# Rescheduling the second and third tower layers of the next-to-last batch tile, with a new PSUM placement for their accumulators

A Trainium2 kernel in raw Bass, reviewed for correctness before it was run.

## The reference

~~~python
import numpy as np
import jax
import jax.numpy as jnp
def _softmax(x, axis=-1):
    return jax.nn.softmax(x, axis=axis)
def _gelu(x):
    return jax.nn.gelu(x, approximate=True)
def _silu(x):
    return jax.nn.silu(x)
def _sigmoid(x):
    return jax.nn.sigmoid(x)
def _layernorm(x, axis=-1, eps=1e-05):
    m = jnp.mean(x, axis=axis, keepdims=True)
    v = jnp.var(x, axis=axis, keepdims=True)
    return (x - m) / jnp.sqrt(v + eps)
def _scatter_add(tgt, idx, src, axis=0):
    return tgt.at[idx].add(src)
def _segment_sum(src, seg, n):
    return jax.ops.segment_sum(src, seg, n)
kernel_name = 'mk_dlrm_tower_d1_rec_r8_7f0ed8'
def setup_inputs(seed: int=0):
    np.random.seed(seed)
    _w = jnp.asarray
    def _rec_inputs():
        import jax
        import jax.numpy as jnp
        _tk = jax.random.key(seed)
        ids = jnp.stack([jax.random.randint(jax.random.fold_in(_tk, 200 + f), (512,), 0, v, jnp.int32) for f, v in enumerate([1000, 1250, 12500, 125000, 1250, 1000, 1250, 1000, 1250, 12500, 1250, 1250, 1250, 1000, 12500, 1000, 12500, 1250, 12500, 1000, 1000, 1000, 1000, 12500, 1250, 1250])], axis=1)
        tbl_0 = 0.05 * jax.random.normal(jax.random.fold_in(_tk, 500 + 0), (1000, 128), jnp.float32)
        tbl_1 = 0.05 * jax.random.normal(jax.random.fold_in(_tk, 500 + 1), (1250, 128), jnp.float32)
        tbl_2 = 0.05 * jax.random.normal(jax.random.fold_in(_tk, 500 + 2), (12500, 128), jnp.float32)
        tbl_3 = 0.05 * jax.random.normal(jax.random.fold_in(_tk, 500 + 3), (125000, 128), jnp.float32)
        tbl_4 = 0.05 * jax.random.normal(jax.random.fold_in(_tk, 500 + 4), (1250, 128), jnp.float32)
        tbl_5 = 0.05 * jax.random.normal(jax.random.fold_in(_tk, 500 + 5), (1000, 128), jnp.float32)
        tbl_6 = 0.05 * jax.random.normal(jax.random.fold_in(_tk, 500 + 6), (1250, 128), jnp.float32)
        tbl_7 = 0.05 * jax.random.normal(jax.random.fold_in(_tk, 500 + 7), (1000, 128), jnp.float32)
        tbl_8 = 0.05 * jax.random.normal(jax.random.fold_in(_tk, 500 + 8), (1250, 128), jnp.float32)
        tbl_9 = 0.05 * jax.random.normal(jax.random.fold_in(_tk, 500 + 9), (12500, 128), jnp.float32)
        tbl_10 = 0.05 * jax.random.normal(jax.random.fold_in(_tk, 500 + 10), (1250, 128), jnp.float32)
        tbl_11 = 0.05 * jax.random.normal(jax.random.fold_in(_tk, 500 + 11), (1250, 128), jnp.float32)
        tbl_12 = 0.05 * jax.random.normal(jax.random.fold_in(_tk, 500 + 12), (1250, 128), jnp.float32)
        tbl_13 = 0.05 * jax.random.normal(jax.random.fold_in(_tk, 500 + 13), (1000, 128), jnp.float32)
        tbl_14 = 0.05 * jax.random.normal(jax.random.fold_in(_tk, 500 + 14), (12500, 128), jnp.float32)
        tbl_15 = 0.05 * jax.random.normal(jax.random.fold_in(_tk, 500 + 15), (1000, 128), jnp.float32)
        tbl_16 = 0.05 * jax.random.normal(jax.random.fold_in(_tk, 500 + 16), (12500, 128), jnp.float32)
        tbl_17 = 0.05 * jax.random.normal(jax.random.fold_in(_tk, 500 + 17), (1250, 128), jnp.float32)
        tbl_18 = 0.05 * jax.random.normal(jax.random.fold_in(_tk, 500 + 18), (12500, 128), jnp.float32)
        tbl_19 = 0.05 * jax.random.normal(jax.random.fold_in(_tk, 500 + 19), (1000, 128), jnp.float32)
        tbl_20 = 0.05 * jax.random.normal(jax.random.fold_in(_tk, 500 + 20), (1000, 128), jnp.float32)
        tbl_21 = 0.05 * jax.random.normal(jax.random.fold_in(_tk, 500 + 21), (1000, 128), jnp.float32)
        tbl_22 = 0.05 * jax.random.normal(jax.random.fold_in(_tk, 500 + 22), (1000, 128), jnp.float32)
        tbl_23 = 0.05 * jax.random.normal(jax.random.fold_in(_tk, 500 + 23), (12500, 128), jnp.float32)
        tbl_24 = 0.05 * jax.random.normal(jax.random.fold_in(_tk, 500 + 24), (1250, 128), jnp.float32)
        tbl_25 = 0.05 * jax.random.normal(jax.random.fold_in(_tk, 500 + 25), (1250, 128), jnp.float32)
        _rk = jax.random.fold_in(_tk, 7)
        r_bottom_output = -0.000520686 + 1.00062 * jax.random.normal(jax.random.fold_in(_rk, 101), (512, 128), jnp.float32)
        W_top1 = 0.0456912 * jax.random.normal(jax.random.fold_in(_tk, 801), (479, 512), jnp.float32)
        W_top2 = 0.0441942 * jax.random.normal(jax.random.fold_in(_tk, 802), (512, 256), jnp.float32)
        W_top3 = 0.0625 * jax.random.normal(jax.random.fold_in(_tk, 803), (256, 1), jnp.float32)
        b_top1 = jnp.zeros((512,), jnp.float32)
        b_top2 = jnp.zeros((256,), jnp.float32)
        return (r_bottom_output, ids, tbl_0, tbl_1, tbl_2, tbl_3, tbl_4, tbl_5, tbl_6, tbl_7, tbl_8, tbl_9, tbl_10, tbl_11, tbl_12, tbl_13, tbl_14, tbl_15, tbl_16, tbl_17, tbl_18, tbl_19, tbl_20, tbl_21, tbl_22, tbl_23, tbl_24, tbl_25, W_top1, b_top1, W_top2, b_top2, W_top3)
    r_bottom_output, ids, tbl_0, tbl_1, tbl_2, tbl_3, tbl_4, tbl_5, tbl_6, tbl_7, tbl_8, tbl_9, tbl_10, tbl_11, tbl_12, tbl_13, tbl_14, tbl_15, tbl_16, tbl_17, tbl_18, tbl_19, tbl_20, tbl_21, tbl_22, tbl_23, tbl_24, tbl_25, W_top1, b_top1, W_top2, b_top2, W_top3 = _rec_inputs()
    def _L0_rec_setup():
        import jax, jax.numpy as jnp
        import numpy as np
        NUM_FEATURES = 27
        _TRIU_I, _TRIU_J = np.triu_indices(NUM_FEATURES, k=1)
        key = jax.random.key(seed)
        k1, k2 = jax.random.split(key)
        bottom_output = jax.random.normal(k1, (2048, 128), dtype=jnp.float32)
        embeddings = jax.random.normal(k2, (2048, 26, 128), dtype=jnp.float32)
        return {'bottom_output': bottom_output, 'embeddings': embeddings}
    _L0_rec_all = _L0_rec_setup()
    _L0_rec_in = {k: v for k, v in _L0_rec_all.items() if k in ()}
    del _L0_rec_all
    return {'r_bottom_output': r_bottom_output, 'ids': ids, 'tbl_0': tbl_0, 'tbl_1': tbl_1, 'tbl_2': tbl_2, 'tbl_3': tbl_3, 'tbl_4': tbl_4, 'tbl_5': tbl_5, 'tbl_6': tbl_6, 'tbl_7': tbl_7, 'tbl_8': tbl_8, 'tbl_9': tbl_9, 'tbl_10': tbl_10, 'tbl_11': tbl_11, 'tbl_12': tbl_12, 'tbl_13': tbl_13, 'tbl_14': tbl_14, 'tbl_15': tbl_15, 'tbl_16': tbl_16, 'tbl_17': tbl_17, 'tbl_18': tbl_18, 'tbl_19': tbl_19, 'tbl_20': tbl_20, 'tbl_21': tbl_21, 'tbl_22': tbl_22, 'tbl_23': tbl_23, 'tbl_24': tbl_24, 'tbl_25': tbl_25, 'W_top1': W_top1, 'b_top1': b_top1, 'W_top2': W_top2, 'b_top2': b_top2, 'W_top3': W_top3}
def reference(r_bottom_output, ids, tbl_0, tbl_1, tbl_2, tbl_3, tbl_4, tbl_5, tbl_6, tbl_7, tbl_8, tbl_9, tbl_10, tbl_11, tbl_12, tbl_13, tbl_14, tbl_15, tbl_16, tbl_17, tbl_18, tbl_19, tbl_20, tbl_21, tbl_22, tbl_23, tbl_24, tbl_25, W_top1, b_top1, W_top2, b_top2, W_top3):
    import jax
    import jax.numpy as jnp
    def _L0_rec_ref(bottom_output, embeddings):
        import jax, jax.numpy as jnp
        import numpy as np
        NUM_FEATURES = 27
        _TRIU_I, _TRIU_J = np.triu_indices(NUM_FEATURES, k=1)
        all_emb = jnp.concatenate([bottom_output[:, None, :], embeddings], axis=1)
        gram = jnp.einsum('bfd,bgd->bfg', all_emb, all_emb)
        return gram[:, _TRIU_I, _TRIU_J]
    e = jnp.stack([tbl_0[ids[:, 0]], tbl_1[ids[:, 1]], tbl_2[ids[:, 2]], tbl_3[ids[:, 3]], tbl_4[ids[:, 4]], tbl_5[ids[:, 5]], tbl_6[ids[:, 6]], tbl_7[ids[:, 7]], tbl_8[ids[:, 8]], tbl_9[ids[:, 9]], tbl_10[ids[:, 10]], tbl_11[ids[:, 11]], tbl_12[ids[:, 12]], tbl_13[ids[:, 13]], tbl_14[ids[:, 14]], tbl_15[ids[:, 15]], tbl_16[ids[:, 16]], tbl_17[ids[:, 17]], tbl_18[ids[:, 18]], tbl_19[ids[:, 19]], tbl_20[ids[:, 20]], tbl_21[ids[:, 21]], tbl_22[ids[:, 22]], tbl_23[ids[:, 23]], tbl_24[ids[:, 24]], tbl_25[ids[:, 25]]], axis=1)
    z = _L0_rec_ref(r_bottom_output, e)
    z = z.reshape(z.shape[0], -1)
    h = jnp.concatenate([z, r_bottom_output], axis=1)
    h = jnp.maximum(h @ W_top1 + b_top1, 0.0)
    h = jnp.maximum(h @ W_top2 + b_top2, 0.0)
    y = h @ W_top3
    return y
_drawn_inputs = setup_inputs
def setup_inputs(seed=0):
    import zlib
    import numpy as np
    out = dict(_drawn_inputs(seed))
    spreads = {'b_top1': (0.0, 0.1), 'b_top2': (0.0, 0.1)}
    factors = {}
    for name, (base, spread) in spreads.items():
        noise = np.random.default_rng([zlib.crc32(name.encode()), seed]).standard_normal(out[name].shape)
        drawn = base * np.exp(spread * noise) if base else spread * noise
        out[name] = jnp.asarray(drawn.astype(out[name].dtype))
    for name, factor in factors.items():
        out[name] = (out[name] * factor).astype(out[name].dtype)
    return out
~~~

## The kernel before

This version passed the check below.

~~~python
import concourse.bass as bass
from concourse import mybir
from contextlib import ExitStack
LOOKED_UP = 7
CHUNKS = 8
def split_tables(rows):
    fit = [i for i, n in enumerate(rows) if n == min(rows) and n % CHUNKS == 0 and n // CHUNKS <= 128]
    looked_up = fit[:LOOKED_UP]
    return [i for i in range(len(rows)) if i not in looked_up], looked_up
def dlrm_tower_kernel(nc, r_dram, ids_dram, tables, w1_pairs_dram, w1_bottom_dram, b1_dram, w2_dram, b2_dram,
                      w3_dram, y_dram):
    fp32, fp32r, fp16, i32 = mybir.dt.float32, mybir.dt.float32r, mybir.dt.float16, mybir.dt.int32
    ALU = mybir.AluOpType
    ACT = mybir.ActivationFunctionType
    BATCH, NTAB = ids_dram.shape
    D = r_dram.shape[1]
    NF = NTAB + 1
    GATHERED, LOOKUPS = split_tables([t.shape[0] for t in tables])
    NX = len(LOOKUPS)
    NGF = 1 + len(GATHERED)
    ROWS = tables[LOOKUPS[0]].shape[0]
    RP = ROWS // CHUNKS
    FP = 32
    TB = 128
    TILES = BATCH // TB
    SG = TB // FP
    NQ = TB // SG
    HALF = NF // 2
    KC = HALF + 1
    CH = 3
    KR = KC * NF // CH
    H1 = w1_bottom_dram.shape[1]
    H2 = w2_dram.shape[1]
    O1, O2 = H1 // 128, H2 // 128
    OB = O1 // 2
    GRP = 4
    GROUPS = [list(range(a, min(a + GRP, NGF))) for a in range(0, NGF, GRP)]
    NG = len(GROUPS)
    ALL = [(t, g) for t in range(TILES) for g in range(NG)]
    EARLY = NX
    FILL = 2
    WAKE = [5, 5]
    UQ = 8
    UNITS = NQ // UQ
    BANK = 512
    ctx = ExitStack()
    with ctx:
        def sb(name, shape, dt=fp32):
            return ctx.enter_context(nc.sbuf_tensor(name, shape, dt))
        def sem(name):
            return ctx.enter_context(nc.semaphore(name))
        ids_all = sb("ids_all", [TB, TILES, NTAB], i32)
        ids_half = sb("ids_half", [TB, TILES, NTAB], fp16)
        raw = sb("raw", [TB, TILES, NGF, D])
        feat_t = sb("feat_t", [D, TILES, NQ, SG, FP])
        gram = sb("gram", [128, NQ, KC])
        pairs = sb("pairs", [TB, KC, FP])
        packed = sb("packed", [TB, KC, NF])
        pairs_t = sb("pairs_t", [KR, CH, TB])
        w1_pairs = sb("w1_pairs", [KR, CH, H1])
        w1_bottom = sb("w1_bottom", [D, H1])
        w2 = sb("w2", [128, O1, H2])
        w3 = sb("w3", [128, O2])
        b1 = sb("b1", [128, O1])
        b2 = sb("b2", [128, O2])
        h1 = sb("h1", [128, O1, TB])
        h2 = sb("h2", [128, O2, TB])
        y_row = sb("y_row", [1, BATCH])
        ident = sb("ident", [128, 128])
        ident_half = sb("ident_half", [128, 128], fp16)
        second = sb("second", [128, UQ, HALF], i32)
        row_int = sb("row_int", [RP, CHUNKS], i32)
        row_no = sb("row_no", [RP, CHUNKS])
        last_row_neg = sb("last_row_neg", [RP, 1])
        act_warm = sb("act_warm", [128, 1])
        zeros = sb("zeros", [128, BANK], fp16)
        above = sb("above", [RP, BATCH])
        NSTAGE = 3
        table = [sb(f"table{i}", [RP, CHUNKS * D]) for i in range(NSTAGE)]
        high = [sb(f"high{i}", [RP, CHUNKS * D], fp32r) for i in range(2)]
        low = [sb(f"low{i}", [RP, CHUNKS * D], fp32r) for i in range(2)]
        ids_row = [sb(f"ids_row{i}", [RP, BATCH]) for i in range(2)]
        onehot = [sb(f"onehot{i}", [RP, CHUNKS, BATCH], fp32r) for i in range(2)]
        turn = [ctx.enter_context(nc.psum_tensor(f"turn{i}", [128, BANK], fp32)) for i in range(2)]
        dots = [ctx.enter_context(nc.psum_tensor(f"dots{i}", [128, UQ, 128], fp32)) for i in range(2)]
        acc = [ctx.enter_context(nc.psum_tensor(f"acc{i}", [128, BANK], fp32)) for i in range(2)]
        def bank(i):
            return dots[i][:, 0:BANK // 128, :].rearrange("p a b -> p (a b)")
        ids_in = sem("ids_in")
        bottom_in = sem("bottom_in")
        table_in = [sem(f"table_in{i}") for i in range(NSTAGE)]
        tower_in = sem("tower_in")
        group_in = [sem(f"group_in{t}_{g}") for t, g in ALL]
        pool_set = sem("pool_set")
        ident_ready = sem("ident_ready")
        mask_quadrant = sem("mask_quadrant")
        lookup_consts = sem("lookup_consts")
        zeros_ready = sem("zeros_ready")
        row_no_ready = sem("row_no_ready")
        distance_ready = sem("distance_ready")
        act_columns_ready = sem("act_columns_ready")
        mask_ready = sem("mask_ready")
        padding_ready = sem("padding_ready")
        high_ready = sem("high_ready")
        low_ready = sem("low_ready")
        ids_spread = sem("ids_spread")
        ids_row_ready = sem("ids_row_ready")
        onehot_ready = sem("onehot_ready")
        looked_up = sem("looked_up")
        lookup_copied = sem("lookup_copied")
        turned = sem("turned")
        group_copied = sem("group_copied")
        unit_done = sem("unit_done")
        first_copied = sem("first_copied")
        folded = sem("folded")
        pairs_ready = sem("pairs_ready")
        packed_ready = sem("packed_ready")
        pairs_turned = sem("pairs_turned")
        pairs_t_act = sem("pairs_t_act")
        pairs_t_dve = sem("pairs_t_dve")
        acc1_done = sem("acc1_done")
        h1_act = sem("h1_act")
        h1_dve = sem("h1_dve")
        acc2_done = sem("acc2_done")
        h2_ready = sem("h2_ready")
        y_done = sem("y_done")
        y_ready = sem("y_ready")
        y_out = sem("y_out")
        TOWER = 6 * 16
        def acc2(t, o):
            if t < TILES - 2:
                return dots[o][:, BANK // 128:, :].rearrange("p a b -> p (a b)")[:, 0:TB]
            return turn[o][:, 0:TB]
        def acc3(t):
            return acc2(t, 0)[0:1, :]
        def groups_after(x):
            return range(x - 1, EARLY) if x == NX - 1 else range(max(x - 1, 0), x)
        def groups_beside(t):
            return range(max(EARLY, (t + 1) * NG), min((t + 2) * NG, len(ALL)))
        block = ctx.enter_context(nc.Block())
        @block.sync
        def _(sp):
            def load_table(x):
                source = tables[LOOKUPS[x]].rearrange("(p c) d -> p (c d)", c=CHUNKS)
                sp.dma_start(table[x % NSTAGE][:], source).then_inc(table_in[x % NSTAGE], 16)
            sp.dma_start(ids_all[:], ids_dram.rearrange("(t p) f -> p t f", p=TB)).then_inc(ids_in, 16)
            for x in range(NSTAGE):
                load_table(x)
            sp.dma_start(raw[:, :, 0, :], r_dram.rearrange("(t p) d -> p t d", p=TB)).then_inc(bottom_in, 16)
            for x in range(NSTAGE, NX):
                sp.wait_ge(low_ready, x - NSTAGE + 1)
                load_table(x)
            sp.dma_start(w1_pairs[:], w1_pairs_dram.rearrange("(c k) n -> k c n", c=CH)).then_inc(tower_in, 16)
            sp.dma_start(w1_bottom[:], w1_bottom_dram).then_inc(tower_in, 16)
            sp.dma_start(w2[:], w2_dram.rearrange("(c p) n -> p c n", p=128)).then_inc(tower_in, 16)
            with nc.allow_non_contiguous_dma(reason="one column of a few hundred values, once"):
                sp.dma_start(w3[:], w3_dram.rearrange("(c p) one -> p (c one)", p=128)).then_inc(tower_in, 16)
                sp.dma_start(b1[:], b1_dram.rearrange("(c p) -> p c", p=128)).then_inc(tower_in, 16)
                sp.dma_start(b2[:], b2_dram.rearrange("(c p) -> p c", p=128)).then_inc(tower_in, 16)
            sp.wait_ge(y_ready, TILES)
            sp.dma_start(y_dram, y_row[:]).then_inc(y_out, 16)
            sp.wait_ge(y_out, 16)
        @block.gpsimd
        def _(pool):
            nc.gpsimd.memset(ident[:], 1.0)
            nc.gpsimd.memset(second[0:FP], 1).then_inc(pool_set, 1)
            pool.wait_ge(pool_set, 1)
            nc.gpsimd.affine_select(out=ident[:], in_=ident[:], compare_op=ALU.is_equal, fill=0.0, base=0,
                                    pattern=[[-1, 128]], channel_multiplier=1).then_inc(ident_ready, 1)
            nc.gpsimd.iota(row_int[:], pattern=[[1, CHUNKS]], base=0, channel_multiplier=CHUNKS).then_inc(ident_ready, 1)
            nc.gpsimd.affine_select(out=second[0:FP], in_=second[0:FP], compare_op=ALU.is_gt, fill=0.0, base=0,
                                    pattern=[[0, UQ], [-1, HALF]], channel_multiplier=1).then_inc(pool_set, 1)
            pool.wait_ge(pool_set, 2)
            nc.gpsimd.affine_select(out=second[0:FP], in_=second[0:FP], compare_op=ALU.is_ge, fill=0.0, base=HALF,
                                    pattern=[[0, UQ], [1, HALF]], channel_multiplier=-1).then_inc(mask_quadrant, 1)
            pool.wait_ge(ids_in, 16)
            for k, (t, g) in enumerate(ALL):
                for f in GROUPS[g]:
                    if f > 0:
                        i = GATHERED[f - 1]
                        nc.gpsimd.indirect_dma_start(
                            out=raw[:, t, f, :], out_offset=None, in_=tables[i],
                            in_offset=bass.IndirectOffsetOnAxis(ap=ids_all[:, t, i:i + 1], axis=0),
                        ).then_inc(group_in[k], 16)
        @block.scalar
        def _(act):
            nc.scalar.activation(act_warm[:], nc.const_aps.tensor(0.0, (128, 1)), ACT.Relu)
            def take_high(x):
                act.wait_ge(table_in[x % NSTAGE], 16 * (x // NSTAGE + 1))
                if x >= 2:
                    act.wait_ge(looked_up, x - 1)
                nc.scalar.copy(high[x % 2][:], table[x % NSTAGE][:]).then_inc(high_ready, 1)
            def copy_ids_row(x):
                act.wait_ge(ids_spread, x + 1)
                if x >= 2:
                    act.wait_ge(onehot_ready, (CHUNKS - 1) * (x - 1))
                    act.wait_ge(distance_ready, x - 1)
                nc.scalar.copy(ids_row[x % 2][:], bank(x % 2)[0:RP, :]).then_inc(ids_row_ready, 1)
            def last_columns(x):
                if x == 0:
                    act.wait_ge(row_no_ready, 2)
                if x >= 2:
                    act.wait_ge(looked_up, x - 1)
                if x >= 1:
                    act.wait_ge(act_columns_ready, x)
                act.wait_ge(ids_row_ready, x + 1)
                nc.scalar.activation(above[:], ids_row[x % 2][:], ACT.Abs, bias=last_row_neg[:]).then_inc(distance_ready, 1)
                act.wait_ge(distance_ready, x + 1)
                nc.scalar.activation(onehot[x % 2][:, CHUNKS - 1, :], above[:], ACT.Relu, bias=1.0,
                                     scale=-1.0).then_inc(act_columns_ready, 1)
            def copy_lookup(x):
                act.wait_ge(looked_up, x + 1)
                nc.scalar.copy(feat_t[:, :, :, :, NGF + x].rearrange("d t q s -> d t s q"),
                               acc[x % 2][:].rearrange("d (t s q) -> d t s q", t=TILES, s=SG)).then_inc(lookup_copied, 1)
            def copy_group(k):
                t, g = ALL[k]
                fs = GROUPS[g]
                act.wait_ge(turned, k + 1)
                nc.scalar.copy(feat_t[:, t, :, :, fs[0]:fs[-1] + 1].rearrange("d q s f -> d f s q"),
                               turn[k % 2][:, 0:len(fs) * TB].rearrange("d (f s q) -> d f s q", s=SG, q=NQ),
                               ).then_inc(group_copied, 1)
            def copy_first(t, u):
                act.wait_ge(unit_done, t * UNITS + u + 1)
                for s in range(SG):
                    own = slice(s * FP, (s + 1) * FP)
                    nc.scalar.copy(gram[own, u * UQ:(u + 1) * UQ, :],
                                   dots[u % 2][own, :, s * NF:s * NF + KC]).then_inc(first_copied, 1)
            def relu1(t):
                act.wait_ge(acc1_done, 2 * t + 1)
                for o in range(OB):
                    last = nc.scalar.activation(h1[:, o, :], acc[0][:, o * TB:(o + 1) * TB], ACT.Relu,
                                                bias=b1[:, o:o + 1])
                last.then_inc(h1_act, 1)
            def relu2(t):
                for o in range(O2):
                    act.wait_ge(acc2_done, t * O2 + o + 1)
                    nc.scalar.activation(h2[:, o, :], acc2(t, o), ACT.Relu, bias=b2[:, o:o + 1]).then_inc(h2_ready, 1)
            copy_ids_row(0)
            take_high(0)
            copy_ids_row(1)
            last_columns(0)
            take_high(1)
            for x in range(NX):
                if x + 1 < NX:
                    last_columns(x + 1)
                copy_lookup(x)
                if x + 2 < NX:
                    take_high(x + 2)
                    copy_ids_row(x + 2)
                for k in groups_after(x):
                    copy_group(k)
            act.wait_ge(tower_in, TOWER)
            for t in range(TILES):
                for u in range(UNITS):
                    copy_first(t, u)
                    if t == TILES - 1 and u == 0:
                        relu2(t - 1)
                if 0 < t < TILES - 1:
                    relu2(t - 1)
                if t == 0:
                    for k in groups_beside(t)[:FILL]:
                        copy_group(k)
                act.wait_ge(pairs_turned, 2 * t + 1)
                nc.scalar.copy(pairs_t[:, 0, :], bank(0)[0:KR, 0:TB]).then_inc(pairs_t_act, 1)
                between = groups_beside(t)[FILL if t == 0 else 0:]
                for k in between[:3]:
                    copy_group(k)
                relu1(t)
                for k in between[3:]:
                    copy_group(k)
            relu2(TILES - 1)
        @block.vector
        def _(dve):
            def clear_padding(t):
                nc.vector.memset(feat_t[:, t, :, :, NF:FP], 0.0).then_inc(padding_ready, 1)
            nc.vector.memset(zeros[:], 0.0).then_inc(zeros_ready, 1)
            clear_padding(0)
            clear_padding(1)
            dve.wait_ge(ids_in, 16)
            dve.wait_ge(ident_ready, 2)
            nc.vector.tensor_copy(ids_half[:], ids_all[:])
            nc.vector.tensor_copy(ident_half[:], ident[:]).then_inc(lookup_consts, 1)
            nc.vector.tensor_copy(row_no[:], row_int[:]).then_inc(row_no_ready, 1)
            nc.vector.tensor_scalar(last_row_neg[:], row_int[:, CHUNKS - 1:CHUNKS], -1.0, None,
                                    ALU.mult).then_inc(row_no_ready, 1)
            def take_low(x):
                dve.wait_ge(high_ready, x + 1)
                nc.vector.tensor_tensor(low[x % 2][:], table[x % NSTAGE][:], high[x % 2][:].bitcast(fp32),
                                        ALU.subtract).then_inc(low_ready, 1)
            def columns(x):
                dve.wait_ge(ids_row_ready, x + 1)
                if x == 0:
                    dve.wait_ge(row_no_ready, 1)
                if x >= 2:
                    dve.wait_ge(looked_up, x - 1)
                for c in range(CHUNKS - 1):
                    nc.vector.tensor_scalar(onehot[x % 2][:, c, :], ids_row[x % 2][:], row_no[:, c:c + 1], None,
                                            ALU.is_equal).then_inc(onehot_ready, 1)
            columns(0)
            take_low(0)
            for x in range(1, NX):
                take_low(x)
                columns(x)
            dve.wait_ge(mask_quadrant, 1)
            for s in range(1, SG):
                nc.vector.tensor_copy(second[s * FP:(s + 1) * FP], second[0:FP]).then_inc(mask_ready, 1)
            dve.wait_ge(mask_ready, SG - 1)
            def fold(t, u):
                for s in range(SG):
                    own = slice(s * FP, (s + 1) * FP)
                    dve.wait_ge(first_copied, (t * UNITS + u) * SG + s + 1)
                    last = nc.vector.copy_predicated(gram[own, u * UQ:(u + 1) * UQ, 0:HALF], second[own],
                                                     dots[u % 2][own, :, s * NF + KC:(s + 1) * NF])
                last.then_inc(folded, 1)
            def copy_y(t):
                dve.wait_ge(y_done, t + 1)
                nc.vector.tensor_copy(y_row[:, t * TB:(t + 1) * TB], acc3(t)).then_inc(y_ready, 1)
            dve.wait_ge(tower_in, TOWER)
            for t in range(TILES):
                for u in range(UNITS):
                    fold(t, u)
                    if t == TILES - 1 and u == 1:
                        copy_y(t - 1)
                dve.wait_ge(folded, (t + 1) * UNITS)
                nc.vector.transpose(pairs[:], gram[:].rearrange("p q k -> p k q")).then_inc(pairs_ready, 1)
                dve.wait_ge(pairs_ready, t + 1)
                nc.vector.tensor_copy(packed[:], pairs[:, :, 0:NF]).then_inc(packed_ready, 1)
                dve.wait_ge(pairs_turned, 2 * t + 2)
                nc.vector.tensor_copy(pairs_t[:, 1:, :].rearrange("k c b -> k (c b)"),
                                      bank(1)[0:KR, 0:(CH - 1) * TB]).then_inc(pairs_t_dve, 1)
                if 0 < t < TILES - 1:
                    copy_y(t - 1)
                dve.wait_ge(acc1_done, 2 * t + 2)
                for o in range(OB, O1):
                    at = (o - OB) * TB
                    last = nc.vector.tensor_scalar(h1[:, o, :], acc[1][:, at:at + TB], b1[:, o:o + 1], 0.0,
                                                   ALU.add, ALU.max)
                last.then_inc(h1_dve, 1)
                if t + 2 < TILES:
                    clear_padding(t + 2)
            copy_y(TILES - 1)
        @block.tensor
        def _(pe):
            def spread_ids(x):
                i = LOOKUPS[x]
                if x >= 2:
                    pe.wait_ge(ids_row_ready, x - 1)
                for t in range(TILES):
                    last = nc.tensor.matmul(bank(x % 2)[0:RP, t * TB:(t + 1) * TB],
                                            ids_half[:, t, i:i + 1].broadcast_to((TB, RP)), ident_half[:],
                                            start=True, stop=True)
                last.then_inc(ids_spread, 1)
            def look_up(x):
                if x >= 2:
                    pe.wait_ge(lookup_copied, x - 1)
                def product(c, part, ready):
                    if c == CHUNKS - 1:
                        pe.wait_ge(act_columns_ready, x + 1)
                    else:
                        pe.wait_ge(onehot_ready, x * (CHUNKS - 1) + c + 1)
                    pe.wait_ge(ready, x + 1)
                    return nc.tensor.matmul(acc[x % 2][:], part[x % 2][:, c * D:(c + 1) * D], onehot[x % 2][:, c, :],
                                            start=(c == 0 and part is high), stop=(c == CHUNKS - 1 and part is low))
                if x == 0:
                    for c in range(CHUNKS):
                        product(c, high, high_ready)
                    for c in range(CHUNKS):
                        last = product(c, low, low_ready)
                else:
                    for c in range(CHUNKS):
                        product(c, high, high_ready)
                        last = product(c, low, low_ready)
                last.then_inc(looked_up, 1)
            def turn_group(k):
                t, g = ALL[k]
                pe.wait_ge(group_in[k], 16 * (len(GROUPS[g]) - (g == 0)))
                if k == 0:
                    pe.wait_ge(bottom_in, 16)
                if k >= 2:
                    pe.wait_ge(group_copied, k - 1)
                for i, f in enumerate(GROUPS[g]):
                    last = nc.tensor.transpose(turn[k % 2][:, i * TB:(i + 1) * TB], raw[:, t, f, :], ident[:])
                last.then_inc(turned, 1)
            def gram_unit(t, u):
                if t * UNITS + u >= 2:
                    pe.wait_ge(folded, t * UNITS + u - 1)
                for i in range(UQ):
                    q = u * UQ + i
                    last = nc.tensor.matmul(dots[u % 2][:, i, 0:SG * NF],
                                            feat_t[:, t, q].rearrange("d s f -> d (s f)"),
                                            feat_t[:, t, q, :, 0:NF], start=True, stop=True)
                last.then_inc(unit_done, 1)
            def acc1(o):
                return acc[o // OB][:, (o % OB) * TB:(o % OB + 1) * TB]
            def layer1_bottom(t):
                if t > 0:
                    pe.wait_ge(h1_act, t)
                    pe.wait_ge(h1_dve, t)
                for o in range(O1):
                    nc.tensor.matmul(acc1(o), w1_bottom[:, o * 128:(o + 1) * 128],
                                     feat_t[:, t, :, :, 0].rearrange("d q s -> d s q"),
                                     start=(o % OB == 0), stop=False, skip_group_check=True)
            def layer1_pairs(t, o, chunks):
                pe.wait_ge(pairs_t_act, t + 1)
                if chunks[-1] > 0:
                    pe.wait_ge(pairs_t_dve, t + 1)
                for c in chunks:
                    last = nc.tensor.matmul(acc1(o), w1_pairs[:, c, o * 128:(o + 1) * 128], pairs_t[:, c, :],
                                            start=False, stop=(c == CH - 1), skip_group_check=True)
                if chunks[-1] == CH - 1 and o % OB == OB - 1:
                    last.then_inc(acc1_done, 1)
            def layer2(t):
                if t < TILES - 2:
                    pe.wait_ge(folded, (t + 2) * UNITS - 1)
                else:
                    pe.wait_ge(group_copied, len(ALL))
                if t > 0:
                    pe.wait_ge(y_ready, t)
                pe.wait_ge(h1_act, t + 1)
                for half in range(2):
                    if half == 1:
                        pe.wait_ge(h1_dve, t + 1)
                    for o in range(O2):
                        if half == 0 and o == 1 and t < TILES - 2:
                            pe.wait_ge(folded, (t + 2) * UNITS)
                        for c in range(half * OB, (half + 1) * OB):
                            last = nc.tensor.matmul(acc2(t, o), w2[:, c, o * 128:(o + 1) * 128], h1[:, c, :],
                                                    start=(c == 0), stop=(c == O1 - 1))
                        if half == 1:
                            last.then_inc(acc2_done, 1)
            def layer3(t):
                for c in range(O2):
                    pe.wait_ge(h2_ready, t * O2 + c + 1)
                    last = nc.tensor.matmul(acc3(t), w3[:, c:c + 1], h2[:, c, :], start=(c == 0), stop=(c == O2 - 1))
                last.then_inc(y_done, 1)
            def wake(n):
                for _ in range(n):
                    nc.tensor.matmul(turn[0][:], zeros[:, 0:128], zeros[:], start=True, stop=True)
            pe.wait_ge(zeros_ready, 1)
            wake(WAKE[0])
            pe.wait_ge(lookup_consts, 1)
            for x in range(2):
                spread_ids(x)
            wake(WAKE[1])
            for x in range(NX):
                look_up(x)
                if x + 2 < NX:
                    spread_ids(x + 2)
                for k in groups_after(x):
                    turn_group(k)
            pe.wait_ge(lookup_copied, NX)
            pe.wait_ge(ids_row_ready, NX)
            pe.wait_ge(tower_in, TOWER)
            for t in range(TILES):
                pe.wait_ge(group_copied, (t + 1) * NG)
                pe.wait_ge(padding_ready, t + 1)
                if t > 1:
                    pe.wait_ge(y_ready, t - 1)
                for u in range(UNITS):
                    gram_unit(t, u)
                    if t == TILES - 1 and u == 0:
                        layer2(t - 1)
                    if t == TILES - 1 and u == 1:
                        layer3(t - 1)
                layer1_bottom(t)
                if 0 < t < TILES - 1:
                    layer2(t - 1)
                if t == 0:
                    for k in groups_beside(t)[:FILL]:
                        turn_group(k)
                pe.wait_ge(packed_ready, t + 1)
                pe.wait_ge(folded, (t + 1) * UNITS)
                for c in range(CH):
                    dst = bank(0)[0:KR, 0:TB] if c == 0 else bank(1)[0:KR, (c - 1) * TB:c * TB]
                    last = nc.tensor.transpose(dst, packed[:].rearrange("b k f -> b (k f)")[:, c * KR:(c + 1) * KR],
                                               ident[:])
                    if c != 1:
                        last.then_inc(pairs_turned, 1)
                if 0 < t < TILES - 1:
                    layer3(t - 1)
                between = groups_beside(t)[FILL if t == 0 else 0:]
                for k in between[:2]:
                    turn_group(k)
                for o in range(O1):
                    layer1_pairs(t, o, [0])
                for o in range(O1):
                    layer1_pairs(t, o, range(1, CH))
                    for k in between[2 + o:3 + o]:
                        turn_group(k)
            layer2(TILES - 1)
            layer3(TILES - 1)
def pair_rows(order):
    features = len(order)
    half = features // 2
    rows, places = [], []
    for k in range(half + 1):
        for f in range(features):
            if k < half and k < f <= k + half:
                other = k + half + 1
            elif 1 <= (k - f) % features <= half:
                other = k
            else:
                continue
            a, b = sorted((order[f], order[other]))
            rows.append(a * features - a * (a + 1) // 2 + b - a - 1)
            places.append(k * features + f)
    return rows, places
def kernel(**inputs):
    import numpy as np
    import concourse.bacc as bacc
    from concourse.bass_utils import run_bass_kernel_spmd
    features = np.asarray(inputs["ids"]).shape[1] + 1
    gathered, looked_up = split_tables([np.asarray(inputs[f"tbl_{i}"]).shape[0] for i in range(features - 1)])
    order = [0] + [i + 1 for i in gathered + looked_up]
    n_pairs = features * (features - 1) // 2
    rows, places = pair_rows(order)
    w1 = np.asarray(inputs["W_top1"])
    w1_pairs = np.zeros(((features // 2 + 1) * features, w1.shape[1]), w1.dtype)
    w1_pairs[places] = w1[rows]
    names = ["r_bottom_output", "ids"] + [f"tbl_{i}" for i in range(features - 1)]
    arrays = {n: np.ascontiguousarray(inputs[n]) for n in names}
    arrays["w1_pairs"] = w1_pairs
    arrays["w1_bottom"] = np.ascontiguousarray(w1[n_pairs:])
    for n in ("b_top1", "W_top2", "b_top2", "W_top3"):
        arrays[n] = np.ascontiguousarray(inputs[n])
    nc = bacc.Bacc("TRN2", target_bir_lowering=False, num_devices=1)
    ap = {n: nc.dram_tensor(f"in_{n}", a.shape, mybir.dt.from_np(a.dtype), kind="ExternalInput").ap()
          for n, a in arrays.items()}
    batch = arrays["ids"].shape[0]
    y = nc.dram_tensor("y", (1, batch), mybir.dt.float32, kind="ExternalOutput").ap()
    dlrm_tower_kernel(nc, ap["r_bottom_output"], ap["ids"], [ap[f"tbl_{i}"] for i in range(features - 1)],
                      ap["w1_pairs"], ap["w1_bottom"], ap["b_top1"], ap["W_top2"], ap["b_top2"], ap["W_top3"], y)
    got = run_bass_kernel_spmd(nc, [{f"in_{n}": a for n, a in arrays.items()}], core_ids=[0])
    return got.results[0]["y"].reshape(batch, 1)
~~~

## The change

The second layer of tile `TILES - 2` is cut in two. Its first half runs at the end of that tile's own trip, and its second half runs in the last trip behind `layer1_bottom`. To let the partial sums live across the trip, both output blocks and the third layer's row move into `turn[0]`, while the last feature group is turned through `turn[1]`. This takes the second and third layers out of the middle of the last tile's gram units.

~~~diff
--- before.py
+++ after.py
@@ -129,11 +129,13 @@
         TOWER = 6 * 16
         def acc2(t, o):
             if t < TILES - 2:
                 return dots[o][:, BANK // 128:, :].rearrange("p a b -> p (a b)")[:, 0:TB]
+            if t == TILES - 2:
+                return turn[0][:, o * TB:(o + 1) * TB]
             return turn[o][:, 0:TB]
         def acc3(t):
-            return acc2(t, 0)[0:1, :]
+            return (turn[0][:, O2 * TB:(O2 + 1) * TB] if t == TILES - 2 else acc2(t, 0))[0:1, :]
         def groups_after(x):
             return range(x - 1, EARLY) if x == NX - 1 else range(max(x - 1, 0), x)
         def groups_beside(t):
             return range(max(EARLY, (t + 1) * NG), min((t + 2) * NG, len(ALL)))
@@ -252,11 +254,9 @@
             act.wait_ge(tower_in, TOWER)
             for t in range(TILES):
                 for u in range(UNITS):
                     copy_first(t, u)
-                    if t == TILES - 1 and u == 0:
-                        relu2(t - 1)
-                if 0 < t < TILES - 1:
+                if t > 0:
                     relu2(t - 1)
                 if t == 0:
                     for k in groups_beside(t)[:FILL]:
                         copy_group(k)
@@ -318,18 +318,16 @@
             dve.wait_ge(tower_in, TOWER)
             for t in range(TILES):
                 for u in range(UNITS):
                     fold(t, u)
-                    if t == TILES - 1 and u == 1:
-                        copy_y(t - 1)
                 dve.wait_ge(folded, (t + 1) * UNITS)
                 nc.vector.transpose(pairs[:], gram[:].rearrange("p q k -> p k q")).then_inc(pairs_ready, 1)
                 dve.wait_ge(pairs_ready, t + 1)
                 nc.vector.tensor_copy(packed[:], pairs[:, :, 0:NF]).then_inc(packed_ready, 1)
                 dve.wait_ge(pairs_turned, 2 * t + 2)
                 nc.vector.tensor_copy(pairs_t[:, 1:, :].rearrange("k c b -> k (c b)"),
                                       bank(1)[0:KR, 0:(CH - 1) * TB]).then_inc(pairs_t_dve, 1)
-                if 0 < t < TILES - 1:
+                if t > 0:
                     copy_y(t - 1)
                 dve.wait_ge(acc1_done, 2 * t + 2)
                 for o in range(OB, O1):
                     at = (o - OB) * TB
@@ -408,27 +406,35 @@
                     last = nc.tensor.matmul(acc1(o), w1_pairs[:, c, o * 128:(o + 1) * 128], pairs_t[:, c, :],
                                             start=False, stop=(c == CH - 1), skip_group_check=True)
                 if chunks[-1] == CH - 1 and o % OB == OB - 1:
                     last.then_inc(acc1_done, 1)
-            def layer2(t):
-                if t < TILES - 2:
-                    pe.wait_ge(folded, (t + 2) * UNITS - 1)
-                else:
-                    pe.wait_ge(group_copied, len(ALL))
-                if t > 0:
-                    pe.wait_ge(y_ready, t)
-                pe.wait_ge(h1_act, t + 1)
-                for half in range(2):
-                    if half == 1:
+            def layer2(t, halves=(0, 1)):
+                if 0 in halves:
+                    if t > 0:
+                        pe.wait_ge(y_ready, t)
+                    if t < TILES - 2:
+                        pe.wait_ge(folded, (t + 2) * UNITS - 1)
+                    elif t == TILES - 2:
+                        pe.wait_ge(group_copied, len(ALL) - 1)
+                    else:
+                        pe.wait_ge(group_copied, len(ALL))
+                shared = t == TILES - 2
+                for half in halves:
+                    if half == 0:
+                        pe.wait_ge(h1_act, t + 1)
+                    else:
                         pe.wait_ge(h1_dve, t + 1)
                     for o in range(O2):
                         if half == 0 and o == 1 and t < TILES - 2:
                             pe.wait_ge(folded, (t + 2) * UNITS)
                         for c in range(half * OB, (half + 1) * OB):
                             last = nc.tensor.matmul(acc2(t, o), w2[:, c, o * 128:(o + 1) * 128], h1[:, c, :],
-                                                    start=(c == 0), stop=(c == O1 - 1))
-                        if half == 1:
+                                                    start=(c == 0 and not (shared and o > 0)), stop=(c == O1 - 1),
+                                                    skip_group_check=shared)
+                        if half == 1 and not shared:
                             last.then_inc(acc2_done, 1)
+                if shared and 1 in halves:
+                    last.then_inc(acc2_done, O2)
             def layer3(t):
                 for c in range(O2):
                     pe.wait_ge(h2_ready, t * O2 + c + 1)
                     last = nc.tensor.matmul(acc3(t), w3[:, c:c + 1], h2[:, c, :], start=(c == 0), stop=(c == O2 - 1))
@@ -457,14 +463,12 @@
                 if t > 1:
                     pe.wait_ge(y_ready, t - 1)
                 for u in range(UNITS):
                     gram_unit(t, u)
-                    if t == TILES - 1 and u == 0:
-                        layer2(t - 1)
-                    if t == TILES - 1 and u == 1:
-                        layer3(t - 1)
                 layer1_bottom(t)
-                if 0 < t < TILES - 1:
+                if t == TILES - 1:
+                    layer2(t - 1, [1])
+                elif t > 0:
                     layer2(t - 1)
                 if t == 0:
                     for k in groups_beside(t)[:FILL]:
                         turn_group(k)
@@ -475,9 +479,9 @@
                     last = nc.tensor.transpose(dst, packed[:].rearrange("b k f -> b (k f)")[:, c * KR:(c + 1) * KR],
                                                ident[:])
                     if c != 1:
                         last.then_inc(pairs_turned, 1)
-                if 0 < t < TILES - 1:
+                if t > 0:
                     layer3(t - 1)
                 between = groups_beside(t)[FILL if t == 0 else 0:]
                 for k in between[:2]:
                     turn_group(k)
@@ -485,9 +489,13 @@
                     layer1_pairs(t, o, [0])
                 for o in range(O1):
                     layer1_pairs(t, o, range(1, CH))
                     for k in between[2 + o:3 + o]:
-                        turn_group(k)
+                        if k < len(ALL) - 1:
+                            turn_group(k)
+                if t == TILES - 2:
+                    layer2(t, [0])
+                    turn_group(len(ALL) - 1)
             layer2(TILES - 1)
             layer3(TILES - 1)
 def pair_rows(order):
     features = len(order)
~~~

## The check

The check is the build for the chip, then a run in the instruction-level simulator with its race detector on. The run must end, and the outputs must be finite and agree with the reference within bounds. The ways it can end:

A. it passes
B. a data race: two accesses to the same memory (SBUF, PSUM or DRAM) that nothing orders, a PSUM bank conflict among them
C. a semaphore race: a wait that different increments can meet, or an increment or clear that is not ordered with a wait and can change what the wait sees
D. deadlock or hang: instructions wait on each other for ever, whether the build finds the cycle, the simulator stops, or the run times out
E. NaN or inf turns up in an output or on the way
F. wrong values: finite, but they differ from the reference by more than the check allows
G. a read of memory that was never written or still holds another tile's data, or an access out of bounds
H. the build refuses the kernel: no space, an operand or instruction that the hardware rules do not allow, or a check of the builder such as low-precision accumulation
I. the chip stops the program with an error

## The review, before the run

Sizes: TILES=4, NG=5, so `ALL` has 20 groups. O1=4, O2=2, OB=2, UNITS=4, NX=7. PSUM is full: `turn` has 2 banks, `dots` 4 and `acc` 2.

**Group order, safe.** In trip 2 `between` is 15..19. PE turns 15 and 16, then 17 and 18 inside the `o` loop. Group 19 is skipped by `if k < len(ALL) - 1` and turned once after `layer2(t, [0])`. Group 18 uses `turn[0]`, and `group_copied >= 19` orders its copy before the new sums. Group 19 uses `turn[1]`.

**Accumulation across the trip, safe.** Only o=0, c=0 has `start`. It clears the whole bank's written bits, so o=1, c=0 overwrites its own columns. Nothing else writes `turn[0]` before half 1: `groups_beside(3)` is empty, and the gram, transposes and layer 1 use `dots` and `acc`. Layer 1 already uses this idiom with `skip_group_check`.

**Counts, safe.** `acc2_done` reaches 4 after tiles 0 and 1, jumps to 6 for tile 2, and ends at 8. `relu2(2)` waits for 5 and 6. `h2_ready`, `y_done` and `y_ready` keep their totals. An increment of 2 on a matmul is unusual, since the Trainium skill's overview gives compute semaphores steps of 1; a builder refusal is a small risk.

**Deadlock, none found.** `layer2(2,[0])` needs `y_ready >= 2`, `group_copied >= 19` and `h1_act >= 3`. DVE reaches `copy_y(1)` in trip 2, and ACT reaches `relu1(2)` and `copy_group(18)` without needing group 19. In trip 3 ACT runs `relu2(2)` before its wait on `pairs_turned`, and PE has issued half 1 by then.

**Reuse of h1, h2 and y, safe.** Half 1 precedes `layer1_pairs(3)` on PE, so `acc1_done` orders its reads before `h1` is rewritten. `layer2(3)` waits for `y_ready >= 3` before overwriting `turn[0]`.

**Bank sharing between relu2 and layer3, doubtful.** Formerly `acc2(t, 0)` and `acc2(t, 1)` lay in different banks, and `acc3` reused the o=0 bank. One finished `relu2` was therefore enough before the first layer-3 matmul. For t=2 all three regions now sit in one 2 KiB bank: columns 0–127, 128–255 and 256–383 of `turn[0]`.

Holding `acc2_done` until both blocks finish protects ACT's first read from layer 2. Nothing similar was done for layer 3. `layer3(2)` still runs `pe.wait_ge(h2_ready, t * O2 + c + 1)`, so its c=0 matmul needs only `h2_ready >= 5`. That is the end of `relu2` o=0.

ACT may then still be reading `turn[0][:, 128:256]` for o=1 while PE writes `turn[0][0:1, 256:384]`. The columns are disjoint, but both accesses touch the same bank in partitions 0–31. The Trainium skill's PSUM page counts a tensor write against a scalar read in one bank and quadrant as a collision, whatever the columns.

No other chain orders the two:
- `packed_ready >= 4` and `folded >= 16` come from DVE, which in trip 3 waits for ACT before them only through `first_copied`; those copies precede `relu2(2)`.
- The wait for `h2_ready >= 6` stands after the c=0 matmul.
- ACT's pairs copy follows `relu2(2)`, but PE waits for `pairs_t_act` only after layer 3.

The DVE transpose and packing probably delay PE long enough that the accesses do not overlap in time. That is timing, not a semaphore. The prior kernel keeps cross-engine use of each bank and quadrant ordered throughout, for example `first_copied` per quadrant before each fold. Waiting for `t * O2 + O2` before c=0 would close the gap.

**Numerics and layout, safe.** Products and summation order are unchanged, and `copy_y` reads the row that `layer3` wrote.

Least trusted: the first wait in `layer3` for t = TILES − 2.

A 21%, B 66%, C 2%, D 2%, E 1%, F 2%, G 1%, H 4%, I 1%.

Forecast: B.

## The result

The version failed with a data race.

~~~text
PsumBankConflict: PSUM bank conflict (core 0): PE WRITE(turn0) and the earlier Activation READ(turn0) both use PSUM bank 0, partitions 0-31, and nothing orders them: the earlier instruction is Activation instruction #135 and engine PE is only synchronized with Activation instructions through #134. Two engines may not access one 2048-byte PSUM bank within the same 32-partition quadrant at the same time, reads included and whether or not their bytes overlap (here partitions 0-127 on Activation and 0-0 on PE): the bank is one single-ported RAM per partition and the hardware does not arbitrate. On trn2 the NEFF runs to completion and NRT reports TRAINIUM_NC_ERROR_TYPE_PSUM_COLLISION (NRT_EXEC_COMPLETED_WITH_ERR, code 1004), a colliding read can return corrupted data and a colliding Activation or DVE write is mostly dropped; measured for every pairing of a PE write, an Activation read or write and a DVE read or write in one block, clean across quadrants and across banks. Order the two with a semaphore wait, or put them on different banks. (neuron-cc's scheduler fences such pairs, in a pass concourse does not run; Tile serializes the accesses to each PSUM bank.)
Prior Instruction I-560 : ACT Activation wait:S[acc2_done]>=6 out=[dt.float32@h2_set+128:[[256, 128], [1, 128]]] in=[dt.float32@turn0_set+128:[[512, 128], [1, 128]], dt.float32@b2_set+1:[[2, 128], [1, 1]], 1, 0] func=ActivationFunctionType.Relu  update:S[h2_ready]++1
Current Instruction I-1659 :  PE Matmult wait:S[h2_ready]>=5 out=[dt.float32@turn0_set+256:[[512, 1], [1, 128]]] in=[dt.float32@h2_set:[[256, 128], [1, 128]], dt.float32@w3_set:[[2, 128], [1, 1]]] start_tensor_calc=True stop_tensor_calc=False tile_size=(128, 32) tile_position=(0, 0) 
~~~

## The repair

A later version passed the same check. Against the failing version:

~~~diff
--- before.py
+++ after.py
@@ -134,7 +134,7 @@
                 return turn[0][:, o * TB:(o + 1) * TB]
             return turn[o][:, 0:TB]
         def acc3(t):
-            return (turn[0][:, O2 * TB:(O2 + 1) * TB] if t == TILES - 2 else acc2(t, 0))[0:1, :]
+            return (turn[1][:, 0:TB] if t == TILES - 2 else acc2(t, 0))[0:1, :]
         def groups_after(x):
             return range(x - 1, EARLY) if x == NX - 1 else range(max(x - 1, 0), x)
         def groups_beside(t):
~~~

## Why

**The fault.** Three regions of tile 2's upper layers were put into one PSUM bank, while the third layer's first wait was left as it was when they lay in two. `TILES` is 512/128 = 4, so `t == TILES - 2` means t = 2, and `O2` is 2.

These two lines place the regions:

`return turn[0][:, o * TB:(o + 1) * TB]`

`return (turn[0][:, O2 * TB:(O2 + 1) * TB] if t == TILES - 2 else acc2(t, 0))[0:1, :]`

Layer 2 therefore holds columns 0–127 (o=0) and 128–255 (o=1) of `turn[0]`. Layer 3 writes columns 256–383, partition 0. `turn[0]` is 512 fp32 wide, which is one 2 KiB bank.

**Order of events.**
- `acc2_done` stands at 4 after tiles 0 and 1. The last matmul of tile 2's second half raises it by `O2` to 6.
- ACT can then run both activations of `relu2(2)`. The o=0 activation raises `h2_ready` to 5 and the o=1 activation raises it to 6.
- PE in `layer3(2)` executes `pe.wait_ge(h2_ready, t * O2 + c + 1)`. For c=0 that is 2·2+0+1 = 5, so the end of the o=0 activation releases it.
- The o=1 activation may still be reading `turn0_set+128` when PE writes `turn0_set+256`. Both touch the bank in partitions 0–31.

The message shows this pair. The prior instruction waits for `acc2_done` >= 6, reads `turn0_set+128` and writes `h2_set+128`. The current one waits for `h2_ready` >= 5 and writes `turn0_set+256` on one partition. The order known to PE ends at Activation #134, while the read is #135.

No other wait closes the gap. Before `layer3(2)`, PE also waits on `packed_ready` and `folded`. The latest ACT instructions they depend on are the `first_copied` copies of trip 3, which precede `relu2(2)` on ACT. The waits on `h2_ready` >= 6 and on `pairs_t_act` >= 4 come after the c=0 matmul.

In the version before, one activation was enough. `acc2(2, 0)` was in `turn[0]`, `acc2(2, 1)` was in `turn[1]`, and `acc3(2)` reused the columns that o=0 had just finished reading.

**The repair.** The single changed line puts tile 2's `acc3` in `turn[1][:, 0:TB]`. The c=0 matmul and the o=1 activation now use different banks, so `h2_ready` >= 5 is again sufficient.

The new place is ordered on both sides:
- Group 19 was turned through `turn[1]`. PE's wait `pe.wait_ge(group_copied, (t + 1) * NG)` at the head of trip 3 asks for 20, so that copy is complete.
- `layer2(3)` writes both banks only after `y_ready` >= 3. That follows `copy_y(2)`, which follows layer 3's c=1 matmul, which waited for `h2_ready` >= 6.

This is a cure: the two accesses no longer share a bank. The split of `layer2`, `skip_group_check`, the increment by `O2` and the deferred last group are unchanged in the version that passed, so none of them was at fault.

Waiting for `t * O2 + O2` before c=0 should also order the pair, at the cost of holding that matmul until both activations end (not run).

**Not settled.** The message establishes missing order. It does not show that the two accesses overlap in time.

## On a chip

It could do harm on trn2: the Trainium skill's PSUM page reports measured collisions between a TensorE write and a ScalarE read in one bank and quadrant, even at disjoint columns, ending with status 1004 and, in most cases, some wrong data in the read. Here that could spoil part of tile 2's `h2` block for o=1, and so its `y`. It needs the two accesses to overlap in time, and no chip run is shown.

## The review in hindsight

The review forecast B and named the exact pair. The deciding step was to write the three regions as columns of one bank and then put numbers into `layer3`'s wait: "so its c=0 matmul needs only `h2_ready >= 5`. That is the end of `relu2` o=0." It then followed the other waits ahead of `layer3(2)` and found that none reached the o=1 activation, which agrees with the tool's #134 and #135.

It also noticed that the layer-2 side had been guarded by holding `acc2_done` until both blocks were done, with nothing similar for layer 3.

Its proposed later wait is a valid alternative by the code but was not run; the repair moved the row to `turn[1]` instead. Its small doubt about the increment of 2 was needless for this check, since the passing version keeps it. Its remark that DVE work probably delays PE long enough remains unsettled.

## What to carry to other kernels

When accumulators that lay in different PSUM banks are packed into one, go over every wait that used to release a write after only part of the reads had finished. Between two engines, disjoint columns give no protection: the unit to order is the bank within a 32-partition quadrant, reads included. For each tensor-engine write, put numbers into its wait and name the last activation or vector access of that bank that the wait covers. If one access is left over, wait for it or move the write to another bank; in the new bank, check again that earlier and later accesses by the other engines are ordered with the write, and that its `start` does not clear the written bits of a sum still open there.
